# A change to a kernel

A Trainium2 kernel in raw Bass. Each change is traced through the code before it is run; then its result is given, and at the end why.

## The inputs

From the reference program:

~~~python
kernel_name = 'mk_gnn_resnorm_d2_gnn_r8_bf14f5'
~~~

The reference program's inputs, by name, type and shape:

~~~text
x: float32 [1250, 512]
src: int32 [21250]
dst: int32 [21250]
edge_attr_4: float32 [21250, 4]
L0_gnn_Ws_self: float32 [3, 512, 512]
L0_gnn_Ws_neigh: float32 [3, 512, 512]
L0_gnn_bs: float32 [3, 512]
L1_gnn_mesh_nfeat: float32 [40962, 512]
L1_gnn_emb_W0: float32 [4, 512]
L1_gnn_emb_b0: float32 [512]
L1_gnn_emb_W1: float32 [512, 512]
L1_gnn_emb_b1: float32 [512]
L1_gnn_emb_g: float32 [512]
L1_gnn_emb_b: float32 [512]
L1_gnn_edge_W0: float32 [1536, 512]
L1_gnn_edge_b0: float32 [512]
L1_gnn_edge_W1: float32 [512, 512]
L1_gnn_edge_b1: float32 [512]
L1_gnn_edge_g: float32 [512]
L1_gnn_edge_beta: float32 [512]
L1_gnn_node_W0: float32 [1024, 512]
L1_gnn_node_b0: float32 [512]
L1_gnn_node_W1: float32 [512, 512]
L1_gnn_node_b1: float32 [512]
L1_gnn_node_g: float32 [512]
L1_gnn_node_beta: float32 [512]
~~~

## The kernel

This version passes the check below. Parts that the changes do not touch are left out, as marked.

~~~python
from contextlib import ExitStack
import concourse.bass as bass
from concourse import mybir
F32 = mybir.dt.float32
F32R = mybir.dt.float32r
BF16 = mybir.dt.bfloat16
I32 = mybir.dt.int32
I16 = mybir.dt.int16
ALU = mybir.AluOpType
ACT = mybir.ActivationFunctionType
AX = mybir.AxisListType
ds = bass.ds
P = 128
N = 1250
E = 21250
D = 512
A4 = 4
KC = D // P
NB = 10
NPB = N // NB
EP, EC = 125, E // 125
# ... lines 22 to 24 left out
STK = 32
EPS = 1e-5
SCAT = 17
GROUP = 4
GROUPS = TILES // GROUP
assert TILES % GROUP == 0 and EC % (2 * SCAT) == 0 and NPB * NB == N and EP * EC == E
def product(pe, out, lhs, rhs, chunks):
    for i, k in enumerate(chunks):
        pe.matmul(out, lhs[0](k), rhs[0](k), start=(i == 0), stop=False, skip_group_check=True)
        pe.matmul(out, lhs[0](k), rhs[1](k), start=False, stop=False, skip_group_check=True)
        last = pe.matmul(out, lhs[1](k), rhs[0](k), start=False, stop=(i == len(chunks) - 1),
                         skip_group_check=True)
# ... lines 37 to 39 left out
        self.engine, self.sem, self.n = engine, sem, 0
# ... lines 41 to 44 left out
def rows(vector):
    return vector.rearrange("(a n) -> a n", a=1)
def columns(vector):
    return vector.rearrange("(k p) -> p k", p=P)
def chunked(matrix):
    return matrix.rearrange("(k p) n -> p k n", p=P)
def phase_a(nc, ctx, t, scratch, keep):
# ... lines 52 to 58 stand in the diff
    dst_f, bucket, where, part = (sb(n, [EP, EC]) for n in ("dst_f", "bucket", "where", "part"))
    zero = sb("zero", [EP, EC])
    mask, scan = sb("mask", [EP, NB, EC]), sb("scan", [EP, NB, EC])
    totals, offset = sb("totals", [EP, NB]), sb("offset", [EP, NB])
# ... lines 63 to 69 left out
    before, ones = sb("before", [P, P]), sb("ones", [P, P])
# ... lines 71 to 100 left out
        sem(n) for n in ("centred", "turned", "turned_out", "gains_ok", "bias_mm", "cols_ok"))
# ... lines 102 to 109 left out
    matrices = [("square1", w1t[0], w1t[0]), ("fold_edge", w1gt[0], w0a), ("square2", w1t[1], w1t[1]),
                ("fold_node1", w1gt[0], wnb), ("fold_node2", w1gt[1], wnb)]
    vectors = [("lin1", cols[0][:, 0], w1t[0]), ("fold_edge_b", cols[0][:, 1], w0a), ("lin2", cols[1][:, 0], w1t[1]),
# ... lines 113 to 118 stand in the diff
        sp.dma_start(dst_i[:], t["dst"].rearrange("(p j) -> p j", p=EP)).then_inc(edges_in, 16)
        sp.dma_start(src_i[:], t["src"].rearrange("(p j) -> p j", p=EP)).then_inc(edges_in, 16)
        sp.dma_start(attr_in[:], t["edge_attr_4"].rearrange("(p j) a -> p (j a)", p=EP)).then_inc(edges_in, 16)
        sp.wait_ge(dve_const, 3)
        sp.dma_start(scratch["records"].rearrange("(p t) f -> p (t f)", p=P), pads[:]).then_inc(pads_out, 16)
        sp.dma_start(w1[0][:], chunked(t["L1_gnn_emb_W1"])).then_inc(weights_in, 16)
        sp.dma_start(w1[1][:], chunked(t["L1_gnn_edge_W1"])).then_inc(weights_in, 16)
        sp.dma_start(w0a[:], chunked(t["L1_gnn_edge_W0"][0:D, :])).then_inc(weights_in, 16)
        sp.dma_start(w0b[:], chunked(t["L1_gnn_edge_W0"][D:2 * D, :])).then_inc(weights_in, 16)
        sp.dma_start(wnb[:], chunked(t["L1_gnn_node_W0"][D:2 * D, :])).then_inc(weights_in, 16)
        for i, names in enumerate((("emb_b1", "emb_g", "emb_b"), ("edge_b1", "edge_g", "edge_beta"))):
            for j, name in enumerate(names):
# ... lines 131 to 134 left out
        for j in range(NJ):
            name, i = matrices[j // KC][0], j % KC
            sp.wait_ge(job_out_ok, j + 1)
            sp.dma_start(scratch[name][i * P:(i + 1) * P, :], jobs_out[j % 2][:]).then_inc(job_out[j % 2], 16)
        for r in range(len(vectors)):
            sp.wait_ge(row_out_ok, r + 1)
            sp.dma_start(rows(scratch[vectors[r][0]]), rows_out[r % 2][:]).then_inc(job_out[r % 2], 16)
        with sp.Fori(0, NB // 2 - 1) as i:
# ... lines 143 to 145 left out
            for u in range(2):
                sp.wait_ge(mesh_ok, 2 * i + u + 1)
                sp.dma_start(scratch["mesh_table"][ds((2 * i + u) * NPB, NPB), :], mesh_out[u][:]).then_inc(mesh_stored[u], 16)
        for u in range(2):
            n = NB - 2 + u
            sp.wait_ge(mesh_ok, n + 1)
            sp.dma_start(scratch["mesh_table"][n * NPB:(n + 1) * NPB, :], mesh_out[u][:]).then_inc(mesh_stored[u], 16)
        for u in range(2):
            sp.wait_ge(scattered[u], 16 * EC // 2)
        sp.dma_start(recs[:], scratch["records"].rearrange("(p t) f -> p t f", p=P)).then_inc(recs_in, 16)
# ... lines 156 to 159 left out
    def _(pool):
# ... lines 161 to 167 left out
        pool.affine_select(out=k["ident"][:], in_=k["ident"][:], compare_op=ALU.not_equal, fill=1.0, base=0,
# ... lines 169 to 171 left out
        def stage(u, j, fixed):
# ... lines 173 to 181 left out
            for c in range(SCAT):
                pool.indirect_dma_start(scratch["records"], bass.IndirectOffsetOnAxis(ap=stage_row[u][:, c:c + 1], axis=0),
# ... lines 184 to 192 left out
    def _(dve):
        chain = Chain(dve, dve_chain)
        dve.memset(k["ident"][:], 0.0).then_inc(dve_const, 1)
# ... lines 196 to 225 left out
        chain.after(dve.tensor_scalar(counts[:], bank[1][:, 0:NB], float(P - 1), None, ALU.add))
# ... lines 227 to 230 left out
        chain.after(dve.tensor_tensor_scan(out=ends[:], data0=tiles_f[:], data1=k["zeros"][:, 0:NB],
                                           initial=0.0, op0=ALU.add, op1=ALU.add))
        chain.after(dve.tensor_tensor(starts[:], ends[:], tiles_f[:], ALU.subtract))
        chain.after(dve.tensor_scalar(offset[:], starts[0:EP, :], float(P), -1.0, ALU.mult, ALU.add))
        chain.after(dve.tensor_tensor(offset[:], offset[:], bank[0][0:EP, 0:NB], ALU.add))
        for c in range(NB):
            to = where if c == 0 else part
            chain.after(dve.scalar_tensor_tensor(out=to[:], in0=scan[:, c, :], scalar=offset[:, c:c + 1], in1=mask[:, c, :],
                                                 op0=ALU.add, op1=ALU.mult))
            if c:
                chain.after(dve.tensor_tensor(where[:], where[:], part[:], ALU.add))
# ... lines 242 to 244 left out
        chain.after(dve.scalar_tensor_tensor(out=row_i[:], in0=slot_lo[:], scalar=float(TILES), in1=slot_hi[:],
                                             op0=ALU.mult, op1=ALU.add))
# ... lines 247 to 254 left out
        chain.after(dve.tensor_tensor(tile_step[:], tile_bucket[:, 1:], tile_bucket[:, :TILES], ALU.subtract))
        chain.after(dve.scalar_tensor_tensor(out=tile_flag[:], in0=tile_bucket[:, :TILES], scalar=1.0, in1=tile_step[:],
                                             op0=ALU.add, op1=ALU.mult))
# ... lines 258 to 287 left out
        dve.tensor_scalar(k["floor"][:], bank[3][:, 0:2], 1.0 / D, EPS, ALU.mult, ALU.add).then_inc(dve_const, 1)
        def mesh_copy(n, u, fixed):
# ... lines 290 to 292 left out
            dve.tensor_copy(mesh_out[u][:], bank[6 + u][0:NPB, :]).then_inc(mesh_ok, 1)
# ... lines 294 to 312 left out
    def _(act):
# ... lines 314 to 326 left out
        for r in range(len(vectors)):
            act.wait_ge(job_mm, NJ + r + 1)
            act.wait_ge(job_out[r % 2], 16 * (NJ // 2) + 16 * (r // 2))
            act.activation(rows_out[r % 2][:], bank[r % 2][0:1, :], ACT.Copy).then_inc(row_out_ok, 1)
        def mesh_copy(n, u, fixed):
# ... lines 332 to 334 left out
            act.activation(mesh_t[u][:, :, 0:NPB],
                           bank[4 + u][:].rearrange("p (k n) -> p k n", k=KC)[:, :, 0:NPB], ACT.Copy).then_inc(mesh_t_ok, 1)
# ... lines 337 to 342 left out
        for c in range(NB):
# ... lines 344 to 350 left out
            act.activation(k["degree"][:, c:c + 1], bank[3][:, 0:1], ACT.Copy).then_inc(counts_copied, 1)
            if c < NB - 1:
# ... lines 353 to 355 left out
                act.activation(bank[3][:, 0:2], zeros16[:, 0:2], ACT.Copy).then_inc(wiped, 1)
    @block.tensor
    def _(pe):
# ... lines 359 to 362 left out
        pe.matmul(bank[1][:, 0:NB], ones[0:EP, :], totals[:], start=True, stop=True).then_inc(totals_mm, 1)
        pe.wait_ge(centred, 3)
        pe.matmul(bank[2][:, 0:2], ones[:], bsum[:], start=True, stop=True).then_inc(bias_mm, 1)
# ... lines 366 to 373 left out
        for i in range(2):
            for c in range(KC):
                last = pe.matmul(bank[3][:, i:i + 1], ones[:], cols[i][:, 3, c:c + 1], start=(c == 0), stop=(c == KC - 1),
                                 skip_group_check=True)
# ... lines 378 to 426 left out
        def count(n, u, fixed):
# ... lines 428 to 433 left out
            pe.matmul(bank[3][:, 0:2], hot_dst[u][:], ones16[:], start=False, stop=False,
                      skip_group_check=True).then_inc(count_mm, 1)
# ... lines 436 to 442 left out
def need(engine, sem, value):
    if not isinstance(value, int) or value > 0:
        engine.wait_ge(sem, value)
# ... lines 446 to 455 left out
def phase_b(nc, ctx, t, scratch, keep):
    def sb(name, shape, dt=F32):
        return ctx.enter_context(nc.sbuf_tensor("b_" + name, shape, dt))
    def sem(name):
        return ctx.enter_context(nc.semaphore("b_" + name))
    bank = [ctx.enter_context(nc.psum_tensor(f"b_bank{i}", [P, 512], F32)) for i in range(8)]
    turn_bank, self_bank, neigh_bank, sum_bank = bank[0:2], bank[2:4], bank[4:6], bank[6:8]
# ... lines 463 to 467 left out
    bias = [sb(f"bias{i}", [NPB, D]) for i in range(2)]
# ... lines 469 to 478 left out
    stats = [sb(f"stats{i}", [NPB, 6]) for i in range(2)]
    moments = [sb(f"moments{i}", [NPB, 2]) for i in range(2)]
    dev = [sb(f"dev{i}", [NPB, 2]) for i in range(2)]
    k = keep
    h_in, w_in, bias_in = sem("h_in"), sem("w_in"), sem("bias_in")
    w_split, split_step, bias_free, chain_sem = sem("w_split"), sem("split_step"), sem("bias_free"), sem("chain")
    degree_ok, hc_ok, turned, ht_hi_ok, ht_lo_ok, prod_mm = (
        sem(n) for n in ("degree_ok", "hc_ok", "turned", "ht_hi_ok", "ht_lo_ok", "prod_mm"))
    self_ok, u_hi_ok, u_lo_ok = sem("self_ok"), sem("u_hi_ok"), sem("u_lo_ok")
    a_hi_ok, a_lo_ok, sum_mm, mixed_ok, h_ok = (sem(n) for n in ("a_hi_ok", "a_lo_ok", "sum_mm", "mixed_ok", "h_ok"))
# ... lines 489 to 503 left out
    def _(sp):
        sp.dma_start(h[:], t["x"].rearrange("(b p) d -> p b d", p=NPB)).then_inc(h_in, 16)
        for q in range(PASSES):
            if q:
                sp.wait_ge(w_split, q)
            for i in range(2):
                sp.dma_start(w[i][:], chunked(weights[q][i])).then_inc(w_in, 16)
            if q < LAYERS:
                if q:
                    sp.wait_ge(self_ok, NB * q)
                sp.dma_start(bias[0][:], rows(t["L0_gnn_bs"][q]).broadcast_to([NPB, D])).then_inc(bias_in, 16)
        sp.wait_ge(self_ok, NB * LAYERS)
        sp.dma_start(bias[0][:], rows(t["L1_gnn_node_b0"]).broadcast_to([NPB, D])).then_inc(bias_in, 16)
        sp.dma_start(bias[1][:], rows(t["L1_gnn_edge_b0"]).broadcast_to([NPB, D])).then_inc(bias_in, 16)
        sp.dma_start(bias2[:], rows(scratch["edge_shift"]).broadcast_to([NPB, D])).then_inc(bias_in, 16)
        def residual(i):
# ... lines 520 to 523 left out
            for u in range(2):
                n = 2 * i + u
                sp.wait_ge(out_ok, n + 1)
                sp.dma_start(node_rows(scratch["x1"], n), out[u][:, 0, :]).then_inc(x1_stored[u], 16)
        pairs(sp, residual)
        def results(i):
            for u in range(2):
                n = 2 * i + u
                sp.wait_ge(u_lo_ok, NB * LAYERS + n + 1)
                sp.dma_start(node_rows(scratch["node_own"], n), out[u][:, 0, :]).then_inc(stored[u], 16)
                sp.dma_start(node_rows(scratch["dst_table"], n), out[u][:, 1, :]).then_inc(stored[u], 16)
# ... lines 535 to 539 left out
    def _(pool):
        for q in range(PASSES):
# ... lines 542 to 547 left out
            pool.tensor_tensor(w_lo[1][:], w[1][:], w_hi[1][:].bitcast(F32), ALU.subtract).then_inc(w_split, 1)
        def deviation(i):
            for u in range(2):
# ... lines 551 to 553 left out
                pool.tensor_tensor(dev[u][:, 1:2], dev[u][:, 0:1], k["half"][0:NPB, :], ALU.pow).then_inc(dev_ok, 1)
        pairs(pool, deviation)
    @block.vector
    def _(dve):
# ... lines 558 to 560 left out
        def low(g, u):
            dve.wait_ge(ht_hi_ok, g + 1)
            need(dve, prod_mm, g - 1)
            dve.tensor_tensor(ht_lo[u][:, :, 0:NPB], spread(turn_bank[u]), ht_hi[u][:, :, 0:NPB].bitcast(F32),
                              ALU.subtract).then_inc(ht_lo_ok, 1)
        for q in range(PASSES):
            def evacuate(i, q=q):
                for u in range(2):
# ... lines 569 to 573 left out
                    if q < LAYERS:
                        dve.tensor_tensor(tile_of(h, n), self_bank[u][0:NPB, :], bias[0][:], ALU.add).then_inc(self_ok, 1)
                        dve.wait_ge(u_hi_ok, g + 1)
                        dve.tensor_tensor(tile_of(u_lo, n), neigh_bank[u][0:NPB, :], tile_of(u_hi, n).bitcast(F32),
                                          ALU.subtract).then_inc(u_lo_ok, 1)
                    else:
# ... lines 580 to 583 left out
                        dve.tensor_tensor(out[u][:, 0, :], self_bank[u][0:NPB, :], bias[0][:], ALU.add)
                        dve.tensor_tensor(out[u][:, 1, :], neigh_bank[u][0:NPB, :], bias[1][:], ALU.add).then_inc(u_lo_ok, 1)
            dve.wait_ge(bias_in, 16 * (q + 1) if q < LAYERS else 16 * (q + 3))
            if q == LAYERS:
                chain.after(dve.tensor_tensor(bias[1][:], bias[1][:], bias2[:], ALU.add))
# ... lines 589 to 592 left out
            def mix(i, q=q):
                for u in range(2):
# ... lines 595 to 597 left out
                    need(dve, sum_mm, g - 1)
                    dve.tensor_tensor(a_lo[u][:], tile_of(k["adj"], n)[0:NPB, :], a_hi[u][:].bitcast(F32),
                                      ALU.subtract).then_inc(a_lo_ok, 1)
                for u in range(2):
# ... lines 602 to 604 left out
                    if q < LAYERS - 1:
                        need(dve, h_ok, g - 1)
# ... lines 607 to 615 left out
                for u in range(2):
                    dve.wait_ge(res_ok, 2 * i + u + 1)
                    dve.bn_stats(stats[u][:], mixed[u][:]).then_inc(stats_ok, 1)
                for u in range(2):
                    dve.wait_ge(stats_ok, 2 * i + u + 1)
                    dve.sem_inc(tick, 1)
                    dve.bn_aggr(moments[u][:], stats[u][:]).then_inc(moments_ok, 1)
                for u in range(2):
                    dve.wait_ge(moments_ok, 2 * i + u + 1)
                    dve.tensor_scalar(dev[u][:, 0:1], moments[u][:, 1:2], EPS, None, ALU.add).then_inc(var_ok, 1)
                for u in range(2):
# ... lines 627 to 630 left out
                    dve.tensor_scalar(tile_of(h, n), mixed[u][:], moments[u][:, 0:1], dev[u][:, 1:2],
                                      ALU.subtract, ALU.mult).then_inc(h_ok, 1)
                    dve.tensor_scalar(out[u][:, 0, :], mixed[u][:], moments[u][:, 0:1], dev[u][:, 1:2],
                                      ALU.subtract, ALU.mult).then_inc(out_ok, 1)
            pairs(dve, mix)
    @block.scalar
    def _(act):
        def copy_h(q, n, u):
            g = NB * q + n
            if q:
                act.wait_ge(h_ok, NB * (q - 1) + n + 1)
            need(act, turned, g - 1)
            act.activation(hc[u][:], tile_of(h, n), ACT.Copy).then_inc(hc_ok, 1)
        def high(g, u):
            act.wait_ge(turned, g + 1)
            need(act, prod_mm, g - 1)
            act.activation(ht_hi[u][:, :, 0:NPB], spread(turn_bank[u]), ACT.Copy).then_inc(ht_hi_ok, 1)
        act.wait_ge(h_in, 16)
        for q in range(PASSES):
            def evacuate(i, q=q):
                for u in range(2):
# ... lines 652 to 656 left out
                    if q < LAYERS:
                        act.wait_ge(prod_mm, g + 1)
                        act.activation(tile_of(u_hi, n), neigh_bank[u][0:NPB, :], ACT.Copy).then_inc(u_hi_ok, 1)
# ... lines 660 to 664 left out
            def rectify(i, q=q):
                for u in range(2):
                    n = 2 * i + u
                    g = NB * q + n
                    need(act, sum_mm, g - 1)
                    act.activation(a_hi[u][:], tile_of(k["adj"], n)[0:NPB, :], ACT.Copy).then_inc(a_hi_ok, 1)
                if q < LAYERS - 1:
                    for u in range(2):
                        n = 2 * i + u
                        act.wait_ge(mixed_ok, NB * q + n + 1)
                        act.activation(tile_of(h, n), mixed[u][:], ACT.Relu).then_inc(h_ok, 1)
            pairs(act, rectify)
    @block.tensor
    def _(pe):
        def turn(g, u):
            pe.wait_ge(hc_ok, g + 1)
            need(pe, ht_lo_ok, g - 1)
            for c in range(KC):
                last = pe.transpose(turn_bank[u][:, c * P:c * P + NPB], hc[u][:, c * P:(c + 1) * P], k["ident"][0:NPB, 0:NPB])
            last.then_inc(turned, 1)
        for q in range(PASSES):
            def multiply(i, q=q):
                for u in range(2):
# ... lines 688 to 692 left out
                    if q < LAYERS:
                        need(pe, self_ok, g - 1)
                    need(pe, u_lo_ok, g - 1)
# ... lines 696 to 705 left out
            def add_up(i, q=q):
                for u in range(2):
                    g = NB * q + 2 * i + u
                    pe.wait_ge(a_lo_ok, g + 1)
                    need(pe, mixed_ok, g - 1)
# ... lines 711 to 714 left out
def phase_c(nc, ctx, t, scratch, keep):
    def sb(name, shape, dt=F32):
        return ctx.enter_context(nc.sbuf_tensor("c_" + name, shape, dt))
    def sem(name):
        return ctx.enter_context(nc.semaphore("c_" + name))
    def psum(name, width=512):
        return ctx.enter_context(nc.psum_tensor("c_" + name, [P, 512], F32))
    feat_bank, var1_bank, edge_bank, turn_bank, var2_bank = (
        psum(n) for n in ("feat_bank", "var1_bank", "edge_bank", "turn_bank", "var2_bank"))
# ... lines 724 to 734 stand in the diff
    stack = sb("stack", [P, GROUP, STK])
    attr_t = sb("attr_t", [P, P], F32R)
    at_nodes = [sb(f"at_nodes{i}", [P, 2], I32) for i in range(4)]
    node_at = sb("node_at", [P, TILES, 2], I32)
    dst_in = sb("dst_in", [P, TILES])
    from_src = [sb(f"from_src{i}", [P, D]) for i in range(4)]
    from_dst = [sb(f"from_dst{i}", [P, D]) for i in range(4)]
    pt_f = [sb(f"pt_f{i}", [P, KC, P]) for i in range(2)]
# ... lines 743 to 750 stand in the diff
    var = [sb(f"var{i}", [P, 4]) for i in range(4)]
    dev = [sb(f"dev{i}", [P, 4]) for i in range(4)]
# ... lines 753 to 760 stand in the diff
    rh_hi = [sb(f"rh_hi{i}", [P, D], F32R) for i in range(2)]
# ... lines 762 to 772 stand in the diff
    var2_mm, var2_ok, bound2_ok, dev2_ok = (sem(n) for n in ("var2_mm", "var2_ok", "bound2_ok", "dev2_ok"))
    rp_hi_ok, rp_lo_ok, rh_hi_ok, rh_lo_ok, hot_ok = (sem(n) for n in ("rp_hi_ok", "rp_lo_ok", "rh_hi_ok", "rh_lo_ok", "hot_ok"))
    sums_mm, sums_read, sums_left = sem("sums_mm"), sem("sums_read"), sem("sums_left")
    def steps(engine, step):
        for u in range(GROUP):
            step(0, u)
        with engine.Fori(1, GROUPS - 1) as i:
            for u in range(GROUP):
                step(i, u)
        for u in range(GROUP):
# ... lines 783 to 785 left out
    def exists(n):
        return not isinstance(n, int) or 0 <= n < TILES
    block = ctx.enter_context(nc.Block())
    @block.sync
    def _(sp):
# ... lines 791 to 810 stand in the diff
            rec = k["recs"][:, g * GROUP:(g + 1) * GROUP, :] if isinstance(g, int) else k["recs"][:, ds(g * GROUP, GROUP), :]
            attr = rec[:, :, F_ATTR:F_ATTR + A4]
            if not isinstance(g, int) or g:
# ... lines 814 to 817 left out
            pool.sem_inc(tick, 1)
            pool.tensor_copy(stack[:, :, 0:A4], attr_hi[:].bitcast(F32))
            pool.tensor_copy(stack[:, :, 5:5 + A4], attr_hi[:].bitcast(F32))
# ... lines 821 to 827 stand in the diff
            pool.wait_ge(at_ok, n + 1)
            pool.sem_inc(tick, 1)
            pool.indirect_dma_start(from_src[u][:], None, scratch["mesh_table"],
                                    bass.IndirectOffsetOnAxis(ap=at_nodes[u][:, 0:1], axis=0)).then_inc(src_in[u], 16)
            pool.indirect_dma_start(from_dst[u][:], None, scratch["dst_table"],
                                    bass.IndirectOffsetOnAxis(ap=at_nodes[u][:, 1:2], axis=0)).then_inc(dst_rows_in[u], 16)
        def add(n, u):
# ... lines 835 to 837 left out
            pool.tensor_tensor(from_src[u][:], from_src[u][:], from_dst[u][:], ALU.add).then_inc(added_ok, 1)
        def step(i, u):
            n = GROUP * i + u
            if exists(n + 3):
                gather(n + 3, (u + 3) % 4)
            if u == 0 and exists(n + GROUP):
                build_stack(i + 1)
            pool.wait_ge(bound1_ok, n + 1)
            pool.tensor_tensor(dev[u][:, 0:1], var[u][:, 2:3], k["half"][:], ALU.pow).then_inc(dev1_ok, 1)
            if exists(n + 1):
                add(n + 1, (u + 1) % 4)
            if exists(n - 1):
                v = (u - 1) % 4
                pool.wait_ge(bound2_ok, n)
                pool.tensor_tensor(dev[v][:, 1:2], var[v][:, 3:4], k["half"][:], ALU.pow).then_inc(dev2_ok, 1)
# ... lines 853 to 859 left out
        pool.tensor_tensor(dev[3][:, 1:2], var[3][:, 3:4], k["half"][:], ALU.pow).then_inc(dev2_ok, 1)
    @block.vector
    def _(dve):
        dve.memset(stack[:], 0.0)
        dve.tensor_copy(node_at[:, :, 0], k["recs"][:, :, F_SRC])
        dve.tensor_copy(node_at[:, :, 1], k["recs"][:, :, F_DSTG])
        dve.tensor_copy(dst_in[:], k["recs"][:, :, F_DST])
        for u in range(4):
# ... lines 868 to 881 stand in the diff
        def low_p(n, u):
            dve.wait_ge(pt_f_ok, n + 1)
            need(dve, edge_mm, n - 1)
            dve.tensor_tensor(pt_lo[u % 2][:], pt_f[u % 2][:], pt_hi[u % 2][:].bitcast(F32), ALU.subtract).then_inc(pt_lo_ok, 1)
        def low_rh(n, u):
            dve.wait_ge(rh_hi_ok, n + 1)
            need(dve, sums_mm, n - 1)
            dve.scalar_tensor_tensor(out=rh_lo[u % 2][:], in0=h[u % 2][:], scalar=dev[u][:, 1:2], in1=rh_hi[u % 2][:].bitcast(F32),
                                     op0=ALU.mult, op1=ALU.subtract).then_inc(rh_lo_ok, 1)
# ... lines 891 to 904 left out
        def variance2(n, u):
            dve.wait_ge(var2_mm, n + 1)
            dve.tensor_tensor_reduce(var2_bank[:], var2_bank[:], h[u % 2][:], 1.0 / D, k["floor"][:, 1:2],
# ... lines 908 to 913 stand in the diff
            dve.tensor_tensor(ht_lo[u % 2][:], turn_bank[:].rearrange("p (k n) -> p k n", k=KC), ht_hi[u % 2][:].bitcast(F32),
                              ALU.subtract).then_inc(ht_lo_ok, 1)
        def step(i, u):
            n = GROUP * i + u
            if exists(n - 3):
# ... lines 919 to 921 left out
            dve.tensor_tensor_reduce(var1_bank[:], var1_bank[:], p[u % 2][:], 1.0 / D, k["floor"][:, 0:1],
                                     ALU.mult, ALU.add, var[u][:, 0:1]).then_inc(var1_ok, 1)
            dve.wait_ge(var1_ok, n + 1)
            dve.tensor_scalar(var[u][:, 2:3], var[u][:, 0:1], EPS, None, ALU.max).then_inc(bound1_ok, 1)
            if exists(n - 2):
                low_rh(n - 2, (u - 2) % 4)
            if exists(n + 1):
                low_p(n + 1, (u + 1) % 4)
            if exists(n - 1):
                low_ht(n - 1, (u - 1) % 4)
            dve.wait_ge(rp_hi_ok, n + 1)
            dve.scalar_tensor_tensor(out=rp_lo[u][:], in0=p[u % 2][:], scalar=dev[u][:, 0:1], in1=rp_hi[u][:].bitcast(F32),
# ... lines 934 to 943 stand in the diff
        low_ht(last, 3)
        leave(last - 2)
        low_rh(last - 1, 2)
        variance2(last, 3)
        leave(last - 1)
        low_rh(last, 3)
# ... lines 950 to 958 stand in the diff
        def turn_out(g):
            act.wait_ge(stack_turned, g + 1)
            act.activation(attr_t[:], turn_bank[:, 0:P], ACT.Copy).then_inc(attr_t_ok, 1)
        def hidden(n, u):
            act.wait_ge(pt_mm, n + 1)
            need(act, pt_lo_ok, n - 1)
            need(act, edge_mm, n - 1)
            act.activation(pt_hi[u % 2][:], feat_bank[:].rearrange("p (k n) -> p k n", k=KC), ACT.Silu).then_inc(pt_hi_ok, 1)
            act.activation(pt_f[u % 2][:], feat_bank[:].rearrange("p (k n) -> p k n", k=KC), ACT.Silu).then_inc(pt_f_ok, 1)
        def hidden_rows(n, u):
            act.wait_ge(p_mm, n + 1)
            need(act, rp_lo_ok, n - 1)
            act.activation(p[u % 2][:], feat_bank[:], ACT.Silu).then_inc(p_ok, 1)
        def high_rh(n, u):
            act.wait_ge(dev2_ok, n + 1)
            need(act, sums_mm, n - 1)
            act.activation(rh_hi[u % 2][:], h[u % 2][:], ACT.Copy, scale=dev[u][:, 1:2]).then_inc(rh_hi_ok, 1)
        def high_ht(n, u):
# ... lines 977 to 1005 stand in the diff
    @block.tensor
    def _(pe):
        def turn_stack(g):
            pe.wait_ge(stack_ok, g + 1)
            pe.transpose(turn_bank[:, 0:P], stack[:].rearrange("p t f -> p (t f)"), k["ident"][:]).then_inc(stack_turned, 1)
        def features(n, u):
            need(pe, p_ok, n)
            part = slice(STK * u, STK * (u + 1))
            for c in range(KC):
                last = pe.matmul(feat_bank[:, c * P:(c + 1) * P], w0[part, c * P:(c + 1) * P], attr_t[part, :],
                                 start=True, stop=True, skip_group_check=True)
            last.then_inc(pt_mm, 1)
        def feature_rows(n, u):
            pe.wait_ge(pt_f_ok, n + 1)
# ... lines 1020 to 1026 stand in the diff
                pe.matmul(to, left[0][:, c, :], m_lo[m][:, c, c * P:], start=False, stop=False, skip_group_check=True)
                last = pe.matmul(to, left[1][:, c, :], m_hi[m][:, c, c * P:], start=False, stop=(c == KC - 1),
# ... lines 1029 to 1042 stand in the diff
            pe.wait_ge(hot_ok, n + 1)
            pe.wait_ge(sums_left, pe.value_load(at(k["tile_bucket1"][0:1, :], n), min_val=1, max_val=NB))
            for bank, part in ((sum_p_bank, rp_hi[u]), (sum_p_bank, rp_lo[u]), (sum_h_bank, rh_hi[u % 2]), (sum_h_bank, rh_lo[u % 2])):
                pe.matmul(bank[:], hot[u][:], part[:], start=False, stop=False, skip_group_check=True)
            pe.matmul(sum_r_bank[:, 0:4], hot[u][:].bitcast(F32), dev[u][:], start=False, stop=False,
                      skip_group_check=True).then_inc(sums_mm, 1)
        def step(i, u):
            n = GROUP * i + u
            if u == GROUP - 1 and exists(n + 1):
                need(pe, ht_lo_ok, n - 1)
                turn_stack(i + 1)
                pe.wait_ge(attr_t_ok, i + 2)
# ... lines 1055 to 1068 stand in the diff
                pe.matmul(edge_bank[:], left[0], m_lo[1][:, c, :], start=False, stop=False, skip_group_check=True)
                last = pe.matmul(edge_bank[:], left[1], m_hi[1][:, c, :], start=False, stop=(c == KC - 1), skip_group_check=True)
            last.then_inc(edge_mm, 1)
            if exists(n - 1):
                variance2(n - 1, (u - 1) % 4)
            if exists(n - 2):
                sums(n - 2, (u - 2) % 4)
        pe.wait_ge(set_up, 1)
# ... lines 1077 to 1083 stand in the diff
        feature_rows(0, 0)
        pe.wait_ge(split_ok, 3)
        steps(pe, step)
        last = TILES - 1
# ... lines 1088 to 1091 left out
def phase_d(nc, ctx, t, scratch, keep, out_dram):
    def sb(name, shape, dt=F32):
        return ctx.enter_context(nc.sbuf_tensor("d_" + name, shape, dt))
    def sem(name):
        return ctx.enter_context(nc.semaphore("d_" + name))
    def psum(name):
        return ctx.enter_context(nc.psum_tensor("d_" + name, [P, 512], F32))
    turn_bank = [psum(f"turn_bank{i}") for i in range(2)]
    small_bank, hidden_bank, hturn_bank, node_bank = (psum(n) for n in ("small_bank", "hidden_bank", "hturn_bank", "node_bank"))
    mats = (scratch["fold_node1"], scratch["fold_node2"], t["L1_gnn_node_W1"])
# ... lines 1102 to 1109 left out
    s_lo = [sb(f"s_lo{j}", [P, KC, P], F32R) for j in range(2)]
    r_t = sb("r_t", [4, NPB])
    own = [sb(f"own{i}", [NPB, D]) for i in range(2)]
# ... lines 1113 to 1119 stand in the diff
    stored = [sem(f"stored{i}") for i in range(2)]
    copied, turned, r_turned, s_hi_ok, s_lo_ok, r_t_ok = (
        sem(n) for n in ("copied", "turned", "r_turned", "s_hi_ok", "s_lo_ok", "r_t_ok"))
    hidden_mm, own_ok, hidden_ok, hidden_turned, nt_hi_ok, nt_lo_ok, node_mm = (
        sem(n) for n in ("hidden_mm", "own_ok", "hidden_ok", "hidden_turned", "nt_hi_ok", "nt_lo_ok", "node_mm"))
# ... lines 1125 to 1128 left out
    block = ctx.enter_context(nc.Block())
    @block.sync
    def _(sp):
        for i, m in enumerate(mats):
            sp.dma_start(m_f[i][:], chunked(m)).then_inc(mat_in, 16)
        sp.wait_ge(zeroed, 1)
        for i, name in enumerate(("node_r1", "node_r2", "node_count")):
            sp.dma_start(row_fold[i:i + 1, :], rows(scratch[name])).then_inc(row_in, 16)
        for to, name in ((b1, "node_b1"), (gain, "node_g"), (shift, "node_beta")):
            sp.dma_start(to[:], rows(t["L1_gnn_" + name]).broadcast_to([NPB, D])).then_inc(row_in, 16)
        def tiles(i):
            for u in range(2):
                n = 2 * i + u
                need(sp, final_ok, n - 1)
                sp.dma_start(own[u][:], node_rows(scratch["node_own"], n)).then_inc(tile_in[u], 16)
                sp.dma_start(x1[u][:], node_rows(scratch["x1"], n)).then_inc(tile_in[u], 16)
# ... lines 1145 to 1152 left out
    def _(pool):
        pool.memset(row_fold[:], 0.0).then_inc(zeroed, 1)
        def tiles(i):
            for u in range(2):
                for norm in range(2):
                    m = 2 * (2 * i + u) + norm
                    pool.wait_ge(var_ok, m + 1)
                    pool.tensor_tensor(dev[:, 1:2], dev[:, 0:1], k["half"][0:NPB, :], ALU.pow).then_inc(dev_ok, 1)
        pairs(pool, tiles)
    @block.vector
    def _(dve):
        for i in range(3):
            dve.wait_ge(mat_hi_ok, i + 1)
            dve.tensor_tensor(m_lo[i][:], m_f[i][:], m_hi[i][:].bitcast(F32), ALU.subtract).then_inc(mat_ok, 1)
        def low_sums(n):
            need(dve, hidden_mm, n)
            dve.wait_ge(r_turned, n + 1)
            dve.tensor_copy(r_t[:], small_bank[0:4, 0:NPB]).then_inc(r_t_ok, 1)
            for j in range(2):
                dve.wait_ge(s_hi_ok, 2 * n + j + 1)
                dve.tensor_tensor(s_lo[j][:, :, 0:NPB], spread(turn_bank[j]), s_hi[j][:, :, 0:NPB].bitcast(F32),
                                  ALU.subtract).then_inc(s_lo_ok, 1)
        def tiles(i):
            for u in range(2):
# ... lines 1177 to 1183 left out
                dve.tensor_tensor(nt_lo[:, :, 0:NPB], spread(hturn_bank), nt_hi[:, :, 0:NPB].bitcast(F32),
                                  ALU.subtract).then_inc(nt_lo_ok, 1)
                at = [0]
                def done(ins):
                    at[0] += 1
                    ins.then_inc(y_step, 1)
# ... lines 1190 to 1198 stand in the diff
                done(dve.tensor_tensor(y[:], y[:], gain[:], ALU.mult))
# ... lines 1200 to 1208 stand in the diff
                    dve.wait_ge(stored[u], (n - u) * 8)
                dve.tensor_scalar(final[u][:], y[:], moments[:, 0:1], dev[:, 1:2], ALU.subtract, ALU.mult).then_inc(final_ok, 1)
                done(dve.memset(stats[:], 0.0))
# ... lines 1212 to 1216 left out
    def _(act):
        for i in range(3):
            act.wait_ge(mat_in, 48)
            act.activation(m_hi[i][:], m_f[i][:], ACT.Copy).then_inc(mat_hi_ok, 1)
        def copy_sums(n, u):
            need(act, turned, 2 * (n - 1))
            need(act, r_turned, n - 1)
            for j, s in enumerate((k["sum_p"], k["sum_h"])):
                act.activation(s_in[j][u][:], tile_of(s, n)[0:NPB, :], ACT.Copy)
            act.activation(r_in[u][:], tile_of(k["sum_r"], n)[0:NPB, :], ACT.Copy).then_inc(copied, 1)
        def high_sums(n):
            need(act, hidden_mm, n)
            for j in range(2):
                act.wait_ge(turned, 2 * n + j + 1)
                act.activation(s_hi[j][:, :, 0:NPB], spread(turn_bank[j]), ACT.Copy).then_inc(s_hi_ok, 1)
        def tiles(i):
            for u in range(2):
# ... lines 1234 to 1238 left out
                act.activation(hidden[:], own[u][:], ACT.Silu).then_inc(hidden_ok, 1)
# ... lines 1240 to 1242 left out
                need(act, node_mm, n)
                act.activation(nt_hi[:, :, 0:NPB], spread(hturn_bank), ACT.Copy).then_inc(nt_hi_ok, 1)
# ... lines 1245 to 1248 left out
    def _(pe):
        def turn_sums(n, u):
            pe.wait_ge(copied, n + 1)
            need(pe, s_lo_ok, 2 * n)
            need(pe, r_t_ok, n)
            for j in range(2):
                for c in range(KC):
                    last = pe.transpose(turn_bank[j][:, c * P:c * P + NPB], s_in[j][u][:, c * P:(c + 1) * P], k["ident"][0:NPB, 0:NPB])
                last.then_inc(turned, 1)
            pe.matmul(small_bank[0:4, 0:NPB], r_in[u][:], k["ident"][0:NPB, 0:NPB], start=True, stop=True).then_inc(r_turned, 1)
        def tiles(i):
            for u in range(2):
# ... lines 1261 to 1263 left out
                need(pe, own_ok, n)
                out = hidden_bank[0:NPB, :]
                pe.matmul(out, r_t[:], row_fold[:], start=True, stop=False, skip_group_check=True)
                for j in range(2):
                    for c in range(KC):
                        pe.matmul(out, s_hi[j][:, c, 0:NPB], m_hi[j][:, c, :], start=False, stop=False, skip_group_check=True)
                        pe.matmul(out, s_hi[j][:, c, 0:NPB], m_lo[j][:, c, :], start=False, stop=False, skip_group_check=True)
                        last = pe.matmul(out, s_lo[j][:, c, 0:NPB], m_hi[j][:, c, :], start=False,
                                         stop=(j == 1 and c == KC - 1), skip_group_check=True)
# ... lines 1273 to 1276 left out
                need(pe, nt_lo_ok, n)
                for c in range(KC):
                    last = pe.transpose(hturn_bank[:, c * P:c * P + NPB], hidden[:, c * P:(c + 1) * P], k["ident"][0:NPB, 0:NPB])
                last.then_inc(hidden_turned, 1)
                pe.wait_ge(nt_lo_ok, n + 1)
                need(pe, y_step, (n - 1) * STEPS + 1)
# ... lines 1283 to 1288 left out
SCRATCH = {"records": (P * TILES, REC), "mesh_table": (N, D), "dst_table": (N, D), "x1": (N, D), "node_own": (N, D),
# ... lines 1290 to 1292 left out
KEEP = {"ident": ([P, P], F32), "grid": ([P, P], F32), "half": ([P, 1], F32), "zeros": ([P, 16], F32),
# ... lines 1294 to 1298 left out
def build(nc, t, outs):
    with ExitStack() as whole:
        scratch = {n: nc.dram_tensor("s_" + n, list(s), F32, kind="Internal").ap() for n, s in SCRATCH.items()}
        keep = {n: whole.enter_context(nc.sbuf_tensor("k_" + n, s, d)) for n, (s, d) in KEEP.items()}
        with ExitStack() as both:
            keep.update({n: both.enter_context(nc.sbuf_tensor("k_" + n, s, d)) for n, (s, d) in KEEP_AB.items()})
            for phase in (phase_a, phase_b):
                with ExitStack() as ctx:
                    phase(nc, ctx, t, scratch, keep)
        keep.update({n: whole.enter_context(nc.sbuf_tensor("k_" + n, s, d)) for n, (s, d) in KEEP_CD.items()})
        with ExitStack() as ctx:
            phase_c(nc, ctx, t, scratch, keep)
        with ExitStack() as ctx:
            phase_d(nc, ctx, t, scratch, keep, outs[0])
_OUTS = [((N, D), "float32")]
def kernel(**inputs):
# ... lines 1315 to 1324 left out
    for i, (shape, dtype) in enumerate(_OUTS):
        dt = _mybir.dt.from_np(_np.dtype(dtype))
        outs.append(nc.dram_tensor(f"out_{i}_dram", shape, dt, kind="ExternalOutput").ap())
# ... lines 1328 to 1331 left out
~~~

## The check

Each version is built for the chip and then run in the instruction-level simulator with its race detector on. The run must end, and the outputs must be finite and agree with the reference within bounds. A version can fail by a data race, a semaphore race, a deadlock, NaN or inf, wrong values, a read of memory that it has not written, or a refusal by the build. The simulator fills memory that was never written with NaN and refuses most reads of bytes that still belong to an earlier tile. The race detector takes semaphore waits and drains, with what follows from them, as order. Queue order serves between TensorE's matmuls and transposes, except in the row-tile case below; on another engine it does not order a compute instruction's write after an earlier compute instruction's read, whatever the distance. It also counts as data races, when nothing orders them, two engines on one PSUM bank and 32-partition quadrant, reads included; two matmuls from different row tiles of one tiling mode into one bank and quadrant; and two Pool instructions in which different Q7 cores both read or both write the same 16 partitions, the cores being counted from each operand's start partition. A wait on an engine's compute instruction covers its earlier compute instructions. Most reads of SBUF or PSUM bytes last written under another tensor's name are refused, padding included.

## Change 1, to the kernel above

~~~diff
--- before.py
+++ after.py
@@ -52,7 +52,9 @@
     def sb(name, shape, dt=F32):
         return ctx.enter_context(nc.sbuf_tensor("a_" + name, shape, dt))
     def sem(name):
-        return ctx.enter_context(nc.semaphore("a_" + name))
+        semaphores.append(nc.alloc_semaphore("a_" + name))
+        return semaphores[-1]
+    semaphores = []
     bank = [ctx.enter_context(nc.psum_tensor(f"a_bank{i}", [P, 512], F32)) for i in range(8)]
     src_i, dst_i = sb("src_i", [EP, EC], I32), sb("dst_i", [EP, EC], I32)
     attr_in = sb("attr_in", [EP, EC * A4])
@@ -113,6 +115,7 @@
                ("edge_shift", cols[0][:, 2], w0a), ("node_r1", cols[0][:, 1], wnb),
                ("node_r2", cols[1][:, 1], wnb), ("node_count", shift_sum, wnb)]
     NJ = len(matrices) * KC
+    ctx.callback(lambda: nc.clear_and_free_semaphores(semaphores))
     block = ctx.enter_context(nc.Block())
     @block.sync
     def _(sp):
@@ -724,11 +727,10 @@
     sum_p_bank, sum_h_bank, sum_r_bank = psum("sum_p_bank"), psum("sum_h_bank"), psum("sum_r_bank")
     mats = ("square1", "fold_edge", "square2")
     biases = ("lin1", "fold_edge_b", "lin2")
-    staging = sb("staging", [P, KC, D])
     m_hi = [sb(f"m_hi{i}", [P, KC, D], F32R) for i in range(3)]
     m_lo = [sb(f"m_lo{i}", [P, KC, D], F32R) for i in range(3)]
-    bias = sb("bias", [2, 3, D], F32R)
-    ones2 = sb("ones2", [2, P], F32R)
+    bias = sb("bias", [P, 3, D])
+    ident = sb("ident", [P, P], F32R)
     w0 = sb("w0", [P, D], F32R)
     zeros16 = sb("zeros16", [P, 512], BF16)
     attr_hi = sb("attr_hi", [P, GROUP, A4], F32R)
@@ -743,8 +745,9 @@
     pt_hi = [sb(f"pt_hi{i}", [P, KC, P], F32R) for i in range(2)]
     pt_lo = [sb(f"pt_lo{i}", [P, KC, P], F32R) for i in range(2)]
     p = [sb(f"p{i}", [P, D]) for i in range(2)]
-    z = [sb(f"z{i}", [P, D]) for i in range(2)]
     h = [sb(f"h{i}", [P, D]) for i in range(2)]
+    h_hi = [sb(f"h_hi{i}", [P, D], F32R) for i in range(2)]
+    h_lo = [sb(f"h_lo{i}", [P, D], F32R) for i in range(2)]
     ht_hi = [sb(f"ht_hi{i}", [P, KC, P], F32R) for i in range(2)]
     ht_lo = [sb(f"ht_lo{i}", [P, KC, P], F32R) for i in range(2)]
     hot = [sb(f"hot{i}", [P, P], F32R) for i in range(4)]
@@ -753,8 +756,7 @@
     with ExitStack() as early:
         def sb_early(name, shape, dt=F32):
             return early.enter_context(nc.sbuf_tensor("c_" + name, shape, dt))
-        bias_f = sb_early("bias_f", [1, 3, D])
-        bias_hi, bias_lo = sb_early("bias_hi", [1, 3, D], F32R), sb_early("bias_lo", [1, 3, D], F32R)
+        staging = sb_early("staging", [P, KC, D])
         w0_f, w0_hi, w0_lo = sb_early("w0_f", [A4 + 1, D]), sb_early("w0_hi", [A4 + 1, D], F32R), sb_early("w0_lo", [A4 + 1, D], F32R)
     rp_hi = [sb(f"rp_hi{i}", [P, D], F32R) for i in range(4)]
     rp_lo = [sb(f"rp_lo{i}", [P, D], F32R) for i in range(4)]
@@ -762,11 +764,14 @@
     rh_lo = [sb(f"rh_lo{i}", [P, D], F32R) for i in range(2)]
     k = keep
     mat_in, small_in, split_ok, mat_hi_ok = sem("mat_in"), sem("small_in"), sem("split_ok"), sem("mat_hi_ok")
+    ident_ok = sem("ident_ok")
     rows_split, placed, set_up, tick, w0_zero = sem("rows_split"), sem("placed"), sem("set_up"), sem("tick"), sem("w0_zero")
     attr_hi_ok, stack_ok, stack_turned, attr_t_ok = (sem(n) for n in ("attr_hi_ok", "stack_ok", "stack_turned", "attr_t_ok"))
     pt_mm, p_mm, pt_hi_ok, pt_f_ok, p_ok, pt_lo_ok = (sem(n) for n in ("pt_mm", "p_mm", "pt_hi_ok", "pt_f_ok", "p_ok", "pt_lo_ok"))
     var1_mm, var1_ok, bound1_ok, dev1_ok = (sem(n) for n in ("var1_mm", "var1_ok", "bound1_ok", "dev1_ok"))
     at_ok, added_ok, edge_mm, z_ok, h_ok = (sem(n) for n in ("at_ok", "added_ok", "edge_mm", "z_ok", "h_ok"))
+    h_lo_ok, bias_in = sem("h_lo_ok"), sem("bias_in")
+    var1_set, edge_set, var2_set = sem("var1_set"), sem("edge_set"), sem("var2_set")
     src_in = [sem(f"src_in{i}") for i in range(4)]
     dst_rows_in = [sem(f"dst_in{i}") for i in range(4)]
     h_turned, ht_hi_ok, ht_lo_ok = sem("h_turned"), sem("ht_hi_ok"), sem("ht_lo_ok")
@@ -791,20 +796,18 @@
         sp.dma_start(w0_f[0:A4, :], t["L1_gnn_emb_W0"]).then_inc(small_in, 16)
         sp.dma_start(w0_f[A4:A4 + 1, :], rows(t["L1_gnn_emb_b0"])).then_inc(small_in, 16)
         for i, name in enumerate(biases):
-            sp.dma_start(bias_f[:, i, :], rows(scratch[name])).then_inc(small_in, 16)
-        sp.wait_ge(rows_split, 4)
+            sp.dma_start(bias[:, i, :], rows(scratch[name]).broadcast_to([P, D])).then_inc(bias_in, 16)
+        sp.dma_start(staging[:], chunked(scratch[mats[0]])).then_inc(mat_in, 16)
+        sp.wait_ge(rows_split, 2)
         sp.wait_ge(w0_zero, 1)
         for j in range(GROUP):
             base = STK * j
             sp.dma_start(w0[base:base + 5, :].bitcast(F32), w0_hi[:].bitcast(F32)).then_inc(placed, 16)
             sp.dma_start(w0[base + 5:base + 10, :].bitcast(F32), w0_lo[:].bitcast(F32)).then_inc(placed, 16)
             sp.dma_start(w0[base + 10:base + 14, :].bitcast(F32), w0_hi[0:A4, :].bitcast(F32)).then_inc(placed, 16)
-        sp.dma_start(bias[0:1, :, :].bitcast(F32), bias_hi[:].bitcast(F32)).then_inc(placed, 16)
-        sp.dma_start(bias[1:2, :, :].bitcast(F32), bias_lo[:].bitcast(F32)).then_inc(placed, 16)
-        for i, name in enumerate(mats):
-            if i:
-                sp.wait_ge(split_ok, i)
-            sp.dma_start(staging[:], chunked(scratch[name])).then_inc(mat_in, 16)
+        for i in (1, 2):
+            sp.wait_ge(split_ok, i)
+            sp.dma_start(staging[:], chunked(scratch[mats[i]])).then_inc(mat_in, 16)
     @block.gpsimd
     def _(pool):
         def build_stack(g):
@@ -821,7 +824,7 @@
             pool.tensor_tensor(stack[:, :, 10:10 + A4], attr, attr_hi[:].bitcast(F32), ALU.subtract).then_inc(stack_ok, 1)
         def gather(n, u):
             if not isinstance(n, int) or n >= 4:
-                pool.wait_ge(z_ok, n - 3)
+                pool.wait_ge(h_ok, n - 3)
                 pool.sem_inc(tick, 1)
             pool.tensor_copy(at_nodes[u][:], node_at[:, n, :] if isinstance(n, int)
                              else node_at[:, ds(n, 1), :].rearrange("p a b -> p (a b)")).then_inc(at_ok, 1)
@@ -868,14 +871,12 @@
             dve.memset(dev[u][:, 2:3], 1.0)
             dve.memset(dev[u][:, 3:4], 0.0)
         dve.memset(zeros16[:], 0.0)
-        dve.memset(ones2[:].bitcast(F32), 1.0)
         dve.memset(w0[:].bitcast(F32), 0.0).then_inc(w0_zero, 1)
         dve.wait_ge(w0_zero, 1)
         dve.memset(stack[:, :, A4:A4 + 1], 1.0)
         dve.memset(stack[:, :, 2 * A4 + 1:2 * A4 + 2], 1.0).then_inc(set_up, 1)
-        dve.wait_ge(rows_split, 2)
+        dve.wait_ge(rows_split, 1)
         dve.tensor_tensor(w0_lo[:], w0_f[:], w0_hi[:].bitcast(F32), ALU.subtract).then_inc(rows_split, 1)
-        dve.tensor_tensor(bias_lo[:], bias_f[:], bias_hi[:].bitcast(F32), ALU.subtract).then_inc(rows_split, 1)
         for i in range(3):
             dve.wait_ge(mat_hi_ok, i + 1)
             dve.tensor_tensor(m_lo[i][:], staging[:], m_hi[i][:].bitcast(F32), ALU.subtract).then_inc(split_ok, 1)
@@ -908,6 +909,10 @@
                                      ALU.mult, ALU.add, var[u][:, 1:2]).then_inc(var2_ok, 1)
             dve.wait_ge(var2_ok, n + 1)
             dve.tensor_scalar(var[u][:, 3:4], var[u][:, 1:2], EPS, None, ALU.max).then_inc(bound2_ok, 1)
+        def low_h(n, u):
+            dve.wait_ge(h_ok, n + 1)
+            need(dve, h_turned, n - 1)
+            dve.tensor_tensor(h_lo[u % 2][:], h[u % 2][:], h_hi[u % 2][:].bitcast(F32), ALU.subtract).then_inc(h_lo_ok, 1)
         def low_ht(n, u):
             dve.wait_ge(ht_hi_ok, n + 1)
             need(dve, var2_mm, n - 1)
@@ -934,10 +939,11 @@
                                      op0=ALU.mult, op1=ALU.subtract).then_inc(rp_lo_ok, 1)
             dve.wait_ge(edge_mm, n + 1)
             dve.wait_ge(added_ok, n + 1)
-            dve.scalar_tensor_tensor(out=z[u % 2][:], in0=edge_bank[:], scalar=dev[u][:, 0:1], in1=from_src[u][:],
+            dve.scalar_tensor_tensor(out=from_src[u][:], in0=edge_bank[:], scalar=dev[u][:, 0:1], in1=from_src[u][:],
                                      op0=ALU.mult, op1=ALU.add).then_inc(z_ok, 1)
             if exists(n - 1):
                 variance2(n - 1, (u - 1) % 4)
+            low_h(n, u)
         low_p(0, 0)
         steps(dve, step)
         last = TILES - 1
@@ -950,9 +956,9 @@
         leave(last)
     @block.scalar
     def _(act):
-        act.wait_ge(small_in, 80)
+        act.wait_ge(small_in, 32)
         act.activation(w0_hi[:], w0_f[:], ACT.Copy).then_inc(rows_split, 1)
-        act.activation(bias_hi[:], bias_f[:], ACT.Copy).then_inc(rows_split, 1)
+        act.activation(ident[:], k["ident"][:], ACT.Copy).then_inc(ident_ok, 1)
         for i in range(3):
             act.wait_ge(mat_in, 16 * (i + 1))
             act.activation(m_hi[i][:], staging[:], ACT.Copy).then_inc(mat_hi_ok, 1)
@@ -977,29 +983,46 @@
             act.wait_ge(h_turned, n + 1)
             need(act, var2_mm, n - 1)
             act.activation(ht_hi[u % 2][:], turn_bank[:].rearrange("p (k n) -> p k n", k=KC), ACT.Copy).then_inc(ht_hi_ok, 1)
+        def bias_into(bank, m, bank_set):
+            act.activation(bank[:], bias[:, m, :], ACT.Copy).then_inc(bank_set, 1)
         def step(i, u):
             n = GROUP * i + u
             if u == GROUP - 1 and exists(n + 1):
                 turn_out(i + 1)
             if exists(n + 1):
                 hidden(n + 1, (u + 1) % 4)
+            if exists(n - 1):
+                need(act, var2_ok, n - 1)
+                bias_into(var2_bank, 2, var2_set)
             if exists(n - 2):
                 high_rh(n - 2, (u - 2) % 4)
             if exists(n + 1):
                 hidden_rows(n + 1, (u + 1) % 4)
             if exists(n - 1):
                 high_ht(n - 1, (u - 1) % 4)
+            if exists(n + 1):
+                act.wait_ge(var1_ok, n + 1)
+                bias_into(var1_bank, 0, var1_set)
             act.wait_ge(dev1_ok, n + 1)
             need(act, sums_mm, n - 3)
             act.activation(rp_hi[u][:], p[u % 2][:], ACT.Copy, scale=dev[u][:, 0:1]).then_inc(rp_hi_ok, 1)
             act.wait_ge(z_ok, n + 1)
             need(act, rh_lo_ok, n - 1)
-            act.activation(h[u % 2][:], z[u % 2][:], ACT.Silu).then_inc(h_ok, 1)
+            need(act, h_turned, n - 1)
+            act.activation(h_hi[u % 2][:], from_src[u][:], ACT.Silu)
+            act.activation(h[u % 2][:], from_src[u][:], ACT.Silu).then_inc(h_ok, 1)
+            if exists(n + 1):
+                bias_into(edge_bank, 1, edge_set)
+        act.wait_ge(bias_in, 48)
+        bias_into(var1_bank, 0, var1_set)
+        bias_into(edge_bank, 1, edge_set)
         turn_out(0)
         hidden(0, 0)
         hidden_rows(0, 0)
         steps(act, step)
         last = TILES - 1
+        act.wait_ge(var2_ok, last)
+        bias_into(var2_bank, 2, var2_set)
         high_ht(last, 3)
         high_rh(last - 1, 2)
         high_rh(last, 3)
@@ -1020,7 +1043,6 @@
             part = slice(STK * u, STK * (u + 1))
             pe.matmul(feat_bank[:], attr_t[part, :], w0[part, :], start=True, stop=True).then_inc(p_mm, 1)
         def square(out, left, m):
-            pe.matmul(out[:], ones2[:], bias[:, m, :], start=True, stop=False, skip_group_check=True)
             for c in range(KC):
                 to = out[:, c * P:]
                 pe.matmul(to, left[0][:, c, :], m_hi[m][:, c, c * P:], start=False, stop=False, skip_group_check=True)
@@ -1029,14 +1051,16 @@
                                  skip_group_check=True)
             return last
         def turn_h(n, u):
-            pe.wait_ge(h_ok, n + 1)
+            pe.wait_ge(h_lo_ok, n + 1)
             need(pe, ht_lo_ok, n)
             for c in range(KC):
-                last = pe.transpose(turn_bank[:, c * P:(c + 1) * P], h[u % 2][:, c * P:(c + 1) * P], k["ident"][:])
+                for part in (h_hi, h_lo):
+                    last = pe.matmul(turn_bank[:, c * P:(c + 1) * P], part[u % 2][:, c * P:(c + 1) * P], ident[:],
+                                     start=(part is h_hi), stop=(part is h_lo), skip_group_check=True)
             last.then_inc(h_turned, 1)
         def variance2(n, u):
             pe.wait_ge(ht_lo_ok, n + 1)
-            need(pe, var2_ok, n)
+            pe.wait_ge(var2_set, n + 1)
             square(var2_bank, (ht_hi[u % 2], ht_lo[u % 2]), 2).then_inc(var2_mm, 1)
         def sums(n, u):
             pe.wait_ge(rp_lo_ok, n + 1)
@@ -1055,14 +1079,13 @@
             if exists(n + 1):
                 features(n + 1, (u + 1) % 4)
             pe.wait_ge(pt_lo_ok, n + 1)
-            need(pe, var1_ok, n)
+            pe.wait_ge(var1_set, n + 1)
             square(var1_bank, (pt_hi[u % 2], pt_lo[u % 2]), 0).then_inc(var1_mm, 1)
             if exists(n + 1):
                 feature_rows(n + 1, (u + 1) % 4)
             if exists(n - 1):
                 turn_h(n - 1, (u - 1) % 4)
-            need(pe, z_ok, n)
-            pe.matmul(edge_bank[:], ones2[:], bias[:, 1, :], start=True, stop=False, skip_group_check=True)
+            pe.wait_ge(edge_set, n + 1)
             for c in range(KC):
                 left = (pt_hi[u % 2][:, c, :], pt_lo[u % 2][:, c, :])
                 pe.matmul(edge_bank[:], left[0], m_hi[1][:, c, :], start=False, stop=False, skip_group_check=True)
@@ -1077,7 +1100,8 @@
         for bank in (sum_p_bank, sum_h_bank, sum_r_bank):
             pe.matmul(bank[:], zeros16[:, 0:P], zeros16[:], start=True, stop=False, skip_group_check=True)
         pe.sem_inc(sums_left, 1)
-        pe.wait_ge(placed, 16 * (3 * GROUP + 2))
+        pe.wait_ge(placed, 16 * 3 * GROUP)
+        pe.wait_ge(ident_ok, 1)
         turn_stack(0)
         pe.wait_ge(attr_t_ok, 1)
         features(0, 0)
@@ -1113,7 +1137,7 @@
     x1 = [sb(f"x1{i}", [NPB, D]) for i in range(2)]
     hidden, y, final = sb("hidden", [NPB, D]), sb("y", [NPB, D]), [sb(f"final{i}", [NPB, D]) for i in range(2)]
     nt_hi, nt_lo = sb("nt_hi", [P, KC, P], F32R), sb("nt_lo", [P, KC, P], F32R)
-    stats, moments, dev = sb("stats", [NPB, 6]), sb("moments", [NPB, 2]), sb("dev", [NPB, 2])
+    stats, moments, dev = (sb(n, [NPB, 8]) for n in ("stats", "moments", "dev"))
     k = keep
     mat_in, row_in, mat_ok, mat_hi_ok, tick, zeroed = (sem(n) for n in ("mat_in", "row_in", "mat_ok", "mat_hi_ok", "tick", "zeroed"))
     tile_in = [sem(f"tile_in{i}") for i in range(2)]
@@ -1190,9 +1214,9 @@
                     dve.wait_ge(y_step, n * STEPS + at[0])
                 dve.wait_ge(node_mm, n + 1)
                 done(dve.tensor_tensor(y[:], node_bank[0:NPB, :], b1[:], ALU.add))
-                done(dve.bn_stats(stats[:], y[:]))
+                done(dve.bn_stats(stats[:, 0:6], y[:]))
                 dve.sem_inc(tick, 1)
-                done(dve.bn_aggr(moments[:], stats[:]))
+                done(dve.bn_aggr(moments[:, 0:2], stats[:, 0:6]))
                 dve.tensor_scalar(dev[:, 0:1], moments[:, 1:2], EPS, None, ALU.add).then_inc(var_ok, 1)
                 dve.wait_ge(dev_ok, 2 * n + 1)
                 done(dve.tensor_scalar(y[:], y[:], moments[:, 0:1], dev[:, 1:2], ALU.subtract, ALU.mult))
@@ -1200,9 +1224,9 @@
                 done(dve.tensor_tensor(y[:], y[:], shift[:], ALU.add))
                 done(dve.tensor_tensor(y[:], y[:], x1[u][:], ALU.add))
                 done(dve.tensor_tensor(y[:], y[:], x1[u][:], ALU.add))
-                done(dve.bn_stats(stats[:], y[:]))
+                done(dve.bn_stats(stats[:, 0:6], y[:]))
                 dve.sem_inc(tick, 1)
-                done(dve.bn_aggr(moments[:], stats[:]))
+                done(dve.bn_aggr(moments[:, 0:2], stats[:, 0:6]))
                 dve.tensor_scalar(dev[:, 0:1], moments[:, 1:2], EPS, None, ALU.add).then_inc(var_ok, 1)
                 dve.wait_ge(dev_ok, 2 * n + 2)
                 if not (isinstance(n, int) and n < 2):
~~~

### Trace

1. Hunks in order.
 - Phase A `sem`: `alloc_semaphore`, with a callback `clear_and_free_semaphores` registered before the Block.
 - Phase C buffers: `staging` becomes early space; `bias` becomes [P,3,D]; `ones2` gives way to `ident`; `z` goes; `h_hi` and `h_lo` arrive.
 - Semaphores: `ident_ok`, `h_lo_ok`, `bias_in`, `var1_set`, `edge_set`, `var2_set` added.
 - SP: bias rows broadcast, first `staging` load moved up, `rows_split` target 2.
 - Pool: `gather` waits on `h_ok`.
 - DVE: `low_h`; z written into `from_src`.
 - ACT: `bias_into` for three banks, two Silu outputs.
 - PE: bias matmuls with `start=True` removed; `turn_h` by matmul pairs; waits on the `*_set` semaphores.
 - Phase D: `stats`, `moments`, `dev` widened to 8 columns and sliced.

2. Phase A semaphores. ExitStack unwinds last in, first out, so the Block closes before the clear runs. Is the clear ordered with waits on other engines? The two helpers' bodies are not printed, and nothing printed shows a wait left pending after the Block closes. No fault is derivable there.

3. Space. Removed persistent: staging 8192 and z 4096. Added: h_hi and h_lo 8192. `bias` stays at 6144 B per partition and `ident` replaces `ones2` at 512 B. Net is -4096. Early space is now 8192 + 3*2048 = 14336 B, under `rp_hi` and `rp_lo` (16384 B). It fits better than before.

4. Overlay. If space is reused in order, `rp_hi[0..3]` lie on `staging`, and `rp_lo[0..2]` on `w0_f`, `w0_hi`, `w0_lo`. The first `rp_hi` write waits `dev1_ok` 1, which follows Pool's wait on `bound1_ok`, a DVE increment behind the third split. The last DVE read of `staging` is covered. `rp_lo` writes follow `rp_hi_ok`; its chain passes PE's `placed` wait (16*12 = 192, twelve DMAs), so the DMA reads of `w0_hi` and `w0_lo` are finished. DVE's own read of `w0_f` incremented `rows_split` to 2, which SP awaited before those DMAs.

5. Setup counts. `small_in`: two DMAs, 32. `bias_in`: three, 48. `rows_split`: ACT gives 1, DVE 2. `mat_in` reaches 16 at once; the loads for i=1 and 2 wait `split_ok` 1 and 2, each after both readers of `staging`. `ident` is written by ACT before `ident_ok`, and PE waits 1.

6. `var1_set`. ACT gives 1 up front. In step n it waits `var1_ok` n+1, writes the bias and gives n+2. PE square(n) waits n+1. For n=0: 1. For n=5: ACT step 4 gave 6. For the last, step last-1 gave last+1. DVE's reduction, which also writes the bank, is over before ACT writes.

7. `edge_set`. ACT writes after its `z_ok` n+1 wait, so DVE has read the bank. `var2_set`: step n gives n after `var2_ok` n-1, meaning tile n-2 is reduced; PE variance2(n-1) wants n. After the loop, ACT waits `var2_ok` last and gives last+1 = TILES. Counts agree and no two engines meet in a bank.

8. Could the new waits form a cycle? ACT step n waits `var1_ok` n+1. DVE's reduction is early in its step, after `var1_mm`; PE's square needs `var1_set` n+1 from ACT step n-1. DVE `low_ht(n-1)` needs ACT `high_ht(n-1)`, already issued. `low_h(n)` ends DVE step n and needs `h_ok` n+1; ACT's Silu there needs `z_ok` n+1, `rh_lo_ok` n-1 and `h_turned` n-1, all from earlier work. PE `turn_h(n-1)` needs `h_lo_ok` n from DVE step n-1. It advances.

9. Reuse of `from_src`. Gather of n waits `h_ok` n-3, i.e. tile n-4, which used the same slot, and covers both Silu reads. `h_hi[u%2]` was last read for n-2 by DVE `low_h` and PE; `h_turned` n-1 covers both, since PE waited `h_lo_ok`. `h_lo` has the same guard in DVE.

10. `turn_h`. Each c does a `start=True` h_hi matmul and then an h_lo one on the same columns. The first clears the bank's bits but sets those 128 columns, so h_lo adds. Earlier columns keep their data. F32R operands are both in SBUF. `need(pe, ht_lo_ok, n)` guards the bank.

11. The seed. `bias_into` is an ACT Copy into PSUM, and `square` now has only `start=False`. The Trainium skill's PSUM page states that ScalarE writes neither set nor clear `has_written`, and that a matmul without first_mm adds where the bit is set and overwrites where it is clear; only 0 is a safe seed. What are the bits before tile 0?

12. Phase C allocates feat, var1, edge, turn, var2 in that order, so if banks are given out in order, `var1_bank` is bank 1, phase B's `turn_bank[1]`. There `turn` does four fp32 transposes to `c * P:c * P + NPB`. They must overwrite old tiles each time, so they act with a start flag. The last, c=3, clears the bank and leaves bits on columns 384..508 only.

13. Is there a `start=True` or priming write to var1 in phase C? The PE setup primes only `sum_p_bank, sum_h_bank, sum_r_bank`. So for tile 0, c=0 with `to=out[:, 0:]` overwrites columns 0..383 and 509..511, losing `lin1`; later matmuls add. From tile 1 all bits are set and the bias survives. Banks 2 and 4 were phase B's `self_bank[0]` and `neigh_bank[0]`, written over 512 columns on partitions 0..124, so their bits are set, by quadrant at least.

14. Effect: `var1` of the first 128 records lacks most of the linear term, giving a finite but wrong scale for those edges. It enters `rp` sums, z and h of tile 0. The size depends on the bias values and the bound, neither printed. The hi/lo splitting throughout suggests a close bound.

15. Phase D: `bn_stats` writes 6 of 8 columns and `bn_aggr` reads those 6. The memset covers all 8. Nothing unwritten is read.

16. Weighing: synchronisation, space and first writes close. The remaining fault is the nonzero ACT seed over cleared bits in bank 1 at tile 0, on every schedule. The forecast is wrong values, with real doubt whether the error exceeds the bound.

Verdict before the run: it gives wrong values (chance of passing: 46 in 100).

### Result

The version failed with a semaphore race.

~~~text
SemaphoreRace: SP (I-1449) increments semaphore 100:b_h_in from 0 to 16 but is not ordered after Pool (I-1445), which cleared it: on hardware the increment may land before that and be discarded.
~~~

## Trying a fix

The message says that SP (I-1449) raises semaphore 100, `b_h_in`, from 0 to 16 without being ordered after Pool's clear (I-1445). Change 1 allocates phase A's semaphores with `alloc_semaphore` and registers `clear_and_free_semaphores` before the Block. On unwinding, the Block closes, Pool clears the numbers, and they are free. Phase B's `sem` takes number 100 for `h_in`. SP's first instruction in phase B loads `h` and increments it, with no wait on Pool. The increment may therefore land before the clear and be lost. The callback line set this off. A repair can put the clear before every engine's phase B work, because any phase B semaphore may reuse a cleared number. A barrier registered just before the clear callback unwinds just after it. No other printed phase clears semaphores this way.

~~~diff
--- before.py
+++ after.py
@@ -116,4 +116,5 @@
                ("node_r2", cols[1][:, 1], wnb), ("node_count", shift_sum, wnb)]
     NJ = len(matrices) * KC
+    ctx.callback(nc.all_engine_barrier)
     ctx.callback(lambda: nc.clear_and_free_semaphores(semaphores))
     block = ctx.enter_context(nc.Block())
~~~

Callbacks unwind in reverse, so the Block closes, Pool clears, and all engines meet before phase B. SP's increment of `b_h_in` then follows the clear, as does every other reuse. No SBUF or PSUM space moves. The hidden risk is the seed in step 13: `var1_bank` at tile 0 may lose `lin1` over cleared bits. That touches 128 of 21250 records, and the error may or may not stay within the bound. Chance of passing: 60 in 100.

The patched version passed the check.

The run confirms that a barrier between the clear and phase B closes the reported race, and that no other fault fails this check; the patched version was not run on a chip. It cures the fault and keeps all of change 1. The bodies of `clear_and_free_semaphores` and `all_engine_barrier` are not printed: that the clear sits on Pool comes from the message, and that the barrier holds SP's increment behind it is borne out by the pass. It gives up any start of phase B by an engine before Pool's clear is done. The pass does not show that `lin1` survives in `var1_bank` at tile 0, since a small error may lie within the bounds.

## Why change 1 failed

The rule is in the message: an increment not ordered after a clear of its semaphore may land first and be discarded. Program order holds the clear for Pool alone. Before change 1, phase A's semaphores came from `nc.semaphore` inside the ExitStack, and that version passed; what leaving that context does is not printed.

A run on a chip could hang. The Trainium skill's architecture page says that engines run in parallel and synchronize only through semaphores. A lost 16 would leave `act.wait_ge(h_in, 16)` waiting for ever (not run).

The trace in hindsight. Step 2 had the unwinding order right, then asked only whether waits were "left pending after the Block closes". That looks back at phase A. It never looked forward to who takes the freed semaphores next. In `build`, `phase_b` follows `phase_a` directly and its `sem` allocates again. A clear must sit on some engine, and no printed line puts the others behind it.

Steps 11 to 16 made the nonzero seed in `var1_bank` the deciding fault. The patched version has the same `bias_into` and `start=False` lines, so that concern did not decide this check. Step 12 rests on an "if" for the bank placement and on an inference that `pe.transpose` carries a start flag; neither is printed. "On every schedule" in step 16 was therefore too strong. Step 16 was also wrong that synchronisation closes, since it carried step 2's gap forward. The Trainium skill's PSUM page still calls only a zero seed safe, and the passing run settles nothing about a chip.

The `*_set` counts of steps 6 and 7 recount correctly.

To carry over. Where a change clears and frees semaphores between phases, find what orders the clear before the first increment or wait by every other engine on the reused ids, and read ExitStack callbacks in reverse to place any barrier.
